# Two-layer graph network with slice attention and a top-two expert layer

A Trainium2 kernel in raw Bass, and a series of changes to it. Each change is traced through the code, then its result is given.

The kernel holds 3125 nodes as 25 tiles of 128 rows, sums over 50000 edges, applies slice attention, and routes each node to two of eight experts. Each phase is an `nc.Block()` in which the engines run side by side; a `Tally` pairs a semaphore with a base, so that `at(k)` names the k-th increment of the present phase and `close(k)` moves the base past it. Twelve semaphores start with one increment from Pool and a base of one. Degrees come from one-hot matmuls accumulated in `ps[0]` and `ps[1]` over 23 trips, and edge sums are gathered, added and scattered in `agg_out_dram`, 128 edges a trip for 391 trips. Expert inputs are scattered into `xs_dram`, 56 tiles pass in pairs through the chosen expert's matmuls, and each result leaves through one of the two slots of `sm2`.

## The inputs

The reference program's inputs, by name, type and shape:

~~~text
x: float32 [3125, 256]
src: int32 [50000]
dst: int32 [50000]
L0_gnn_W: float32 [256, 256]
L0_gnn_b: float32 [256]
L0_ffn_W_fx: float32 [256, 512]
L0_ffn_b_fx: float32 [512]
L0_ffn_W_x: float32 [256, 512]
L0_ffn_b_x: float32 [512]
L0_ffn_W_slice: float32 [64, 64]
L0_ffn_b_slice: float32 [64]
L0_ffn_W_q: float32 [64, 64]
L0_ffn_W_k: float32 [64, 64]
L0_ffn_W_v: float32 [64, 64]
L0_ffn_W_out: float32 [512, 256]
L0_ffn_b_out: float32 [256]
L0_ffn_temperature: float32 [1, 8, 1, 1]
L1_gnn_W1: float32 [256, 256]
L1_gnn_b1: float32 [256]
L1_gnn_W2: float32 [256, 256]
L1_gnn_b2: float32 [256]
L1_gnn_a: float32 [1]
L1_ffn_gate_w: float32 [256, 8]
L1_ffn_gate_b: float32 [8]
L1_ffn_W1: float32 [8, 256, 512]
L1_ffn_b1: float32 [8, 512]
L1_ffn_W2: float32 [8, 512, 256]
L1_ffn_b2: float32 [8, 256]
~~~

## The kernel

This version passes the check below. Parts that the changes do not touch are left out, as marked.

~~~python
from contextlib import ExitStack
import numpy as np
import concourse.bass as bass
from concourse import mybir
F32, F16, I32 = mybir.dt.float32, mybir.dt.float16, mybir.dt.int32
ALU, ACT, AX = mybir.AluOpType, mybir.ActivationFunctionType, mybir.AxisListType
P = 128
N, F, E = 3125, 256, 50000
NC = -(-N // P)
NP = NC * P
LAST = N - (NC - 1) * P
KF = F // P
ET = -(-E // P)
PAD_NODE = 4095
H, G, D = 8, 64, 64
INNER = H * D
NPAIR = INNER // P
X, HID = 8, 512
KH = HID // P
TILES = (2 * N + X * (P - 1)) // P
SLOTS = TILES * P
EPS = 1e-5
U = 5
class Tally:
    def __init__(self, nc, ctx, name):
        self.sem = ctx.enter_context(nc.semaphore(name))
        self.base = 0
    def at(self, k):
        return k + self.base
    def close(self, k):
        self.base += k
class Chain:
    def __init__(self, eng, tally):
        self.eng, self.tally, self.done, self.off = eng, tally, 0, 0
    def __call__(self, ins):
        self.done += 1
        ins.then_inc(self.tally.sem, 1)
        self.eng.wait_ge(self.tally.sem, self.tally.at(self.done + self.off))
    def enter(self, i, per):
        self.kept, self.per = self.done, per
        self.off = i * per
    def leave(self, trips):
        assert self.done - self.kept == self.per, (self.done - self.kept, self.per)
        self.done = self.kept + trips * self.per
        self.off = 0
def build(nc, x, src, dst, g0_w, g0_b, w_fx, b_fx, w_x, b_x, w_slice, b_slice, w_q, w_k, w_v,
# ... lines 47 to 49 left out
    with ctx:
        def sb(name, shape, dt=F32):
            return ctx.enter_context(nc.sbuf_tensor(name, shape, dt))
        def tally(name):
            return Tally(nc, ctx, name)
        def dram(name, shape, dt=F32):
            return nc.dram_tensor(name, shape, dt).ap()
        XR = sb("residual", [P, NC, F])
        Z = sb("normed", [P, NC, F + 4])
        SR = sb("agg_in_out", [P, 2 * NC * F])
        S = SR[:, 0:NC * F].rearrange("p (c f) -> p c f", f=F)
        R = SR[:, NC * F:2 * NC * F].rearrange("p (c f) -> p c f", f=F)
        WT = SR[:, :].rearrange("p (c k) -> p c k", k=INNER)
        BIG = sb("weights", [P, 2 * KH * X * F])
        XB = Z[:, :, :].rearrange("p c f -> p (c f)")[:, 0:X * (HID + F)]
# ... lines 65 to 88 left out
        sm2 = sb("expert_out", [P, 2, F])
        gix = sb("gix", [P, 4], I32)
        fix = sb("fix", [P, 4])
        ps = [ctx.enter_context(nc.psum_tensor(f"bank{k}", [P, 512], F32)) for k in range(8)]
        agg_in_dram = dram("agg_in_dram", (NP, F))
        agg_out_dram = dram("agg_out_dram", (NP, F))
        xs_dram = dram("slots_in", (SLOTS, F))
        ys_dram = dram("slots_out", (SLOTS, F))
        ld, ld2, st, cst, ch, chp, cha = (tally(n) for n in (
            "loaded", "loaded2", "stored", "constants", "dve_step", "pool_step", "act_step"))
        deg_lo, deg_hi, deg_mm, y_ready = (tally(n) for n in (
            "low_onehots", "high_onehots", "degree_tile_summed", "y_ready"))
        f_idx, f_row, f_eq, f_gx, f_ga, f_mm, f_add, f_put = (tally(n) for n in (
            "edge_ids_ready", "ids_in_row", "same_target", "sources_gathered", "sums_gathered",
            "targets_summed", "sums_added", "sums_scattered"))
        t_in, t_tr, t_cp, t_mm, t_out = (tally(n) for n in (
            "row_tile_ready", "transposed", "transpose_copied", "product_ready", "product_used"))
        m_tr, m_cp, m_mm, m_out = (tally(n) for n in (
            "slices_transposed", "slices_copied", "second_product", "second_used"))
        n_a, n_b = tally("third_product"), tally("third_used")
        ysem = [tally(f"tile_stored{k}") for k in range(2)]
        gate = tally("pool_gate")
        gs = [tally(f"gathered{k}") for k in range(12)]
        primed = (deg_mm, t_in, t_tr, t_cp, t_mm, t_out, m_tr, m_cp, m_mm, m_out, n_a, n_b)
        for t in primed:
            t.close(1)
        with nc.Block() as block:
            @block.gpsimd
            def _(pool):
                for t in primed:
                    pool.sem_inc(t.sem, 1)
                step = Chain(pool, chp)
                pool.memset(ones[:], 1.0)
                pool.memset(zeros[:], 0.0)
                pool.memset(ident[:], 0.0)
                pool.memset(before[:], 1.0)
                pool.memset(after[:], 1.0)
                pool.memset(valid[:], 1.0)
                pool.memset(Z[:, :, F:F + 4], 1.0)
                pool.memset(gix[:], 0)
                pool.iota(iota16[:], [[1, P]], base=0, channel_multiplier=0,
                          allow_small_or_imprecise_dtypes=True)
                step(pool.iota(lane[:], [[0, 1]], base=0, channel_multiplier=1,
# ... lines 132 to 143 left out
            def _(dve):
                nc.vector.memset(ed[:], PAD_NODE)
                nc.vector.memset(XR[:, NC - 1, :], 0.0).then_inc(cst.sem, 1)
# ... lines 147 to 166 left out
        EB = 17
# ... lines 168 to 173 left out
        trips = ET // EB
        assert trips * EB == ET
        with nc.Block() as block:
            @block.vector
            def _(dve):
                step = Chain(dve, ch)
                nc.vector.tensor_single_scalar(bits[:, 0], ed[:], P - 1, ALU.bitwise_and)
                nc.vector.tensor_copy(ids[:], ed[:])
                step(nc.vector.tensor_single_scalar(bits[:, 1], ed[:], 7, ALU.logical_shift_right))
                nc.vector.tensor_copy(lo, bits[:, 0])
                step(nc.vector.tensor_copy(hi, bits[:, 1]))
                with dve.Fori(0, trips) as i:
                    dve.wait_ge(deg_mm.sem, deg_mm.at(i))
                    for k in range(2):
                        nc.vector.tensor_tensor(
                            oh_lo[:, k], iota16[:, :].unsqueeze(1).to_broadcast([P, EB, P]),
                            lo[:, k, bass.ds(i * EB, EB)].unsqueeze(2).to_broadcast([P, EB, P]),
                            ALU.is_equal).then_inc(deg_lo.sem, 1)
                        nc.vector.tensor_tensor(
                            oh_hi[:, k], iota16[:, 0:NC].unsqueeze(1).to_broadcast([P, EB, NC]),
                            hi[:, k, bass.ds(i * EB, EB)].unsqueeze(2).to_broadcast([P, EB, NC]),
                            ALU.is_equal).then_inc(deg_hi.sem, 1)
                dve.wait_ge(deg_mm.sem, deg_mm.at(trips + 1))
                for k in range(2):
                    nc.vector.tensor_copy(deg[:, k, :], ps[k][:, 0:NC])
                step(nc.vector.tensor_scalar(dinv[:], ps[1][:, 0:NC], 1.0, None, ALU.add))
                step(nc.vector.tensor_scalar(inv[:], deg[:], 1.0, None, ALU.max))
                nc.vector.reciprocal(dinv[:], dinv[:])
                step(nc.vector.reciprocal(inv[:], inv[:]))
                step(nc.vector.tensor_scalar(deg[:], deg[:], 1.0, None, ALU.min))
                nc.vector.tensor_tensor(inv[:], inv[:], deg[:], ALU.mult).then_inc(y_ready.sem, 1)
                ch.close(step.done)
            @block.tensor
            def _(pe):
                for k in range(2):
                    nc.tensor.matmul(ps[k][:, 0:NC], zero16[:, 0:P], zero16[:, 0:NC], start=True, stop=False)
                with pe.Fori(0, trips) as i:
                    pe.wait_ge(deg_lo.sem, 2 * i + 2)
                    pe.wait_ge(deg_hi.sem, 2 * i + 2)
                    for k in range(2):
                        for t in range(EB):
                            last = nc.tensor.matmul(ps[k][:, 0:NC], oh_lo[:, k, t, :], oh_hi[:, k, t, :],
                                                    start=False, stop=False)
                    last.then_inc(deg_mm.sem, 1)
                for k in range(2):
                    last = nc.tensor.matmul(ps[k][:, 0:NC], zero16[:, 0:P], zero16[:, 0:NC],
                                            start=False, stop=True)
                last.then_inc(deg_mm.sem, 1)
            @block.scalar
            def _(act):
                act.wait_ge(y_ready.sem, 1)
                nc.scalar.activation(dinv[:], dinv[:], ACT.Sqrt).then_inc(y_ready.sem, 1)
        def row(t3, c):
            return t3[:, bass.ds(c, 1), 0:F].rearrange("p a f -> p (a f)")
        def normalise():
            with nc.Block() as block:
                @block.vector
                def _(dve):
                    step = Chain(dve, ch)
                    with dve.Fori(0, NC) as c:
                        nc.vector.bn_stats(bnbuf[:, bass.ds(c, 1), :].rearrange("p a f -> p (a f)"), row(XR, c)
                                           ).then_inc(t_out.sem, 1)
                    dve.wait_ge(t_out.sem, t_out.at(NC))
                    for c in range(NC):
                        last = nc.vector.bn_aggr(stats[:, c, :], bnbuf[:, c, :])
                    step(last)
                    step(nc.vector.tensor_scalar(rstd[:], stats[:, :, 1], EPS, None, ALU.add))
                    nc.vector.reciprocal(rstd[:], rstd[:]).then_inc(t_in.sem, 1)
                    dve.wait_ge(t_cp.sem, t_cp.at(1))
                    with dve.Fori(0, NC) as c:
# ... lines 244 to 251 left out
                def _(act):
                    act.wait_ge(t_in.sem, t_in.at(1))
                    nc.scalar.activation(rstd[:], rstd[:], ACT.Sqrt).then_inc(t_cp.sem, 1)
            t_in.close(1)
# ... lines 256 to 260 left out
                def _(dve):
                    step = Chain(dve, ch)
                    with dve.Fori(0, NC) as c:
                        one = bass.ds(c, 1)
                        nc.vector.tensor_scalar(
                            dst3[:, one, 0:F].rearrange("p a f -> p (a f)"),
                            src3[:, one, 0:F].rearrange("p a f -> p (a f)"),
                            scale[:, one] if scale is not None else 1.0, None, ALU.mult)
                    ch.close(step.done)
        def sum_over_edges(a, b):
            with nc.Block() as block:
                @block.sync
                def _(sp):
                    sp.dma_start(agg_in_dram.rearrange("(c p) f -> p c f", p=P), S).then_inc(st.sem, 16)
                    sp.wait_ge(st.sem, st.at(16))
                @block.gpsimd
                def _(pool):
                    for c in range(NC):
                        pool.dma_start(agg_out_dram[c * P:(c + 1) * P, :], zeros[:, 0:F]).then_inc(f_put.sem, 16)
                    pool.wait_ge(f_put.sem, f_put.at(16 * NC))
            st.close(16)
            f_put.close(16 * NC)
            with nc.Block() as block:
                @block.vector
                def _(dve):
                    step = Chain(dve, ch)
                    with dve.Fori(0, ET) as j:
                        step.enter(j, 4)
                        one = bass.ds(j, 1)
                        dve.wait_ge(f_put.sem, f_put.at(j * 16))
                        nc.vector.tensor_copy(fix[:, 0:1], ids[:, b, one])
                        nc.vector.tensor_scalar(gix[:, 0:1], ids[:, a, one], float(NP - 1), None, ALU.min)
                        nc.vector.tensor_scalar(gix[:, 1:2], ids[:, b, one], float(NP - 1), None, ALU.min)
                        step(nc.vector.tensor_copy(wk[:, 0, 0:P], ids[:, b, one].to_broadcast([P, P])))
                        dve.sem_inc(f_idx.sem, 1)
                        dve.wait_ge(f_row.sem, f_row.at(j + 1))
                        step(nc.vector.tensor_scalar(wk[:, 0, P:2 * P], ps[0][:, 0:P], fix[:, 0:1], None,
                                                     ALU.is_equal))
                        nc.vector.tensor_tensor(wn[:, 0, 0:P], wk[:, 0, P:2 * P], after[:], ALU.mult
                                                ).then_inc(f_eq.sem, 1)
                        dve.wait_ge(f_eq.sem, f_eq.at(j + 1))
                        step(nc.vector.tensor_reduce(fix[:, 1:2], wn[:, 0, 0:P], AX.X, ALU.add))
                        step(nc.vector.scalar_tensor_tensor(gix[:, 2:3], fix[:, 1:2], float(2 * PAD_NODE),
                                                            fix[:, 0:1], ALU.mult, ALU.add))
                        dve.wait_ge(f_ga.sem, f_ga.at(16 * (j + 1)))
                        dve.wait_ge(f_mm.sem, f_mm.at(j + 1))
                        nc.vector.tensor_tensor(tT[:, 0, :], tb[:, 1, :], ps[1][:, 0:F], ALU.add
                                                ).then_inc(f_add.sem, 1)
                    step.leave(ET)
                    ch.close(step.done)
                @block.tensor
                def _(pe):
                    with pe.Fori(0, ET) as j:
                        pe.wait_ge(f_idx.sem, f_idx.at(j + 1))
                        nc.tensor.matmul(ps[0][:, 0:P], wk[:, 0, 0:P], ident[:], start=True, stop=True
                                         ).then_inc(f_row.sem, 1)
                        pe.wait_ge(f_eq.sem, f_eq.at(j + 1))
                        pe.wait_ge(f_gx.sem, f_gx.at(16 * (j + 1)))
                        nc.tensor.matmul(ps[1][:, 0:F], wk[:, 0, P:2 * P], tb[:, 0, :], start=True, stop=True
                                         ).then_inc(f_mm.sem, 1)
                @block.gpsimd
                def _(pool):
                    limit = pool.to_reg(NP - 1)
                    with pool.Fori(0, ET) as j:
                        pool.wait_ge(f_idx.sem, f_idx.at(j + 1))
                        pool.sem_inc(gate.sem, 1)
                        pool.indirect_dma_start(
                            out=tb[:, 0, :], out_offset=None, in_=agg_in_dram,
                            in_offset=bass.IndirectOffsetOnAxis(ap=gix[:, 0:1], axis=0),
                            bounds_check=limit, oob_is_err=False).then_inc(f_gx.sem, 16)
                        pool.indirect_dma_start(
                            out=tb[:, 1, :], out_offset=None, in_=agg_out_dram,
                            in_offset=bass.IndirectOffsetOnAxis(ap=gix[:, 1:2], axis=0),
                            bounds_check=limit, oob_is_err=False).then_inc(f_ga.sem, 16)
                        pool.wait_ge(f_add.sem, f_add.at(j + 1))
                        pool.sem_inc(gate.sem, 1)
                        pool.indirect_dma_start(
                            out=agg_out_dram, in_=tT[:, 0, :], in_offset=None,
                            out_offset=bass.IndirectOffsetOnAxis(ap=gix[:, 2:3], axis=0),
                            bounds_check=limit, oob_is_err=False).then_inc(f_put.sem, 16)
                    pool.wait_ge(f_put.sem, f_put.at(16 * ET))
            for t, k in ((f_idx, ET), (f_row, ET), (f_eq, ET), (f_mm, ET), (f_add, ET),
                         (f_gx, 16 * ET), (f_ga, 16 * ET), (f_put, 16 * ET)):
                t.close(k)
            with nc.Block() as block:
                @block.sync
                def _(sp):
                    sp.dma_start(R, agg_out_dram.rearrange("(c p) f -> p c f", p=P)).then_inc(ld.sem, 16)
                    sp.wait_ge(ld.sem, ld.at(16))
            ld.close(16)
        def early(j):
            return -1 if j else 0
        def graph_product(kw, prepare, steps_in, consume, steps_out):
            with nc.Block() as block:
                @block.vector
                def _(dve):
                    step = Chain(dve, ch)
                    per = U * (steps_in + steps_out)
                    with dve.Fori(0, NC // U) as i:
                        step.enter(i, per)
                        for j in range(U):
                            n = i * U + j
                            dve.wait_ge(t_tr.sem, t_tr.at(n + early(j)))
                            prepare(dve, step, n, tb[:, j % 2, :])
                            dve.sem_inc(t_in.sem, 1)
                            dve.wait_ge(t_mm.sem, t_mm.at(n + 1))
                            consume(dve, step, n, ps[2 + j % 2][:, 0:F])
                            dve.sem_inc(t_out.sem, 1)
                    step.leave(NC // U)
                    ch.close(step.done)
                @block.scalar
                def _(act):
                    with act.Fori(0, NC // U) as i:
                        for j in range(U):
                            n = i * U + j
                            act.wait_ge(t_tr.sem, t_tr.at(n + 1))
                            act.wait_ge(t_mm.sem, t_mm.at(n + early(j)))
                            nc.scalar.copy(tT[:, j % 2, :], ps[j % 2][:, 0:F]).then_inc(t_cp.sem, 1)
                @block.tensor
                def _(pe):
                    with pe.Fori(0, NC // U) as i:
                        for j in range(U):
                            n = i * U + j
                            pe.wait_ge(t_in.sem, t_in.at(n + 1))
                            pe.wait_ge(t_cp.sem, t_cp.at(n + early(j)))
                            for k in range(KF):
                                last = nc.tensor.transpose(ps[j % 2][:, k * P:(k + 1) * P],
                                                           tb[:, j % 2, k * P:(k + 1) * P], ident[:])
                            last.then_inc(t_tr.sem, 1)
                            pe.wait_ge(t_cp.sem, t_cp.at(n + 1))
                            pe.wait_ge(t_out.sem, t_out.at(n + early(j)))
                            for k in range(KF):
                                last = nc.tensor.matmul(ps[2 + j % 2][:, 0:F], tT[:, j % 2, k * P:(k + 1) * P],
                                                        gw[:, kw, k, :], start=(k == 0), stop=(k == KF - 1))
                            last.then_inc(t_mm.sem, 1)
# ... lines 396 to 422 left out
            def _(sp):
                sp.wait_ge(cst.sem, cst.at(1))
                sp.dma_start(wx, w_x.rearrange("(k p) n -> p k n", p=P)).then_inc(ld.sem, 16)
                sp.dma_start(wfx, w_fx.rearrange("(k p) n -> p k n", p=P)).then_inc(ld.sem, 16)
                sp.dma_start(wo, w_out.rearrange("(t p) f -> p t f", p=P)).then_inc(ld.sem, 16)
                sp.dma_start(bfx, b_fx.partition_broadcast(P)).then_inc(ld.sem, 16)
                with nc.allow_non_contiguous_dma(reason="a bias as columns, once"):
                    sp.dma_start(bcol, b_x.rearrange("(t p) -> p t", p=P)).then_inc(ld.sem, 16)
                sp.dma_start(it, temperature.rearrange("a h b c -> (a h b c)").partition_broadcast(P)
                             ).then_inc(ld.sem, 16)
                sp.dma_start(bsl, b_slice.partition_broadcast(P)).then_inc(ld.sem, 16)
                for k, w in enumerate((w_slice, w_q, w_k, w_v)):
                    for h in range(2):
                        sp.dma_start(two[h * 64:h * 64 + 64, k, h * 64:h * 64 + 64], w).then_inc(ld.sem, 16)
                sp.wait_ge(ld.sem, ld.at(16 * 15))
            @block.gpsimd
            def _(pool):
                pool.memset(two, 0.0).then_inc(cst.sem, 1)
# ... lines 441 to 444 left out
            def _(pe):
                for t in range(NPAIR):
                    for k in range(KF):
                        last = nc.tensor.transpose(ps[t % 2][:, (2 * (t // 2) + k) * P:(2 * (t // 2) + k + 1) * P],
                                                   wx[:, k, t * P:(t + 1) * P], ident[:])
                last.then_inc(t_tr.sem, 1)
                pe.wait_ge(t_cp.sem, t_cp.at(1))
                for k in range(KF):
                    for t in range(NPAIR):
                        nc.tensor.matmul(ps[2 + k][:, t * P:(t + 1) * P], wxT[:, t, k * P:(k + 1) * P],
                                         two[:, 0, :], start=True, stop=True)
                for t in range(NPAIR):
                    last = nc.tensor.matmul(ps[4][:, t * P:(t + 1) * P], colb[:, t, :], two[:, 0, :],
                                            start=True, stop=True)
                last.then_inc(t_mm.sem, 1)
# ... lines 460 to 513 left out
            def _(act):
                with act.Fori(0, NC // U) as i:
                    for j in range(U):
                        n, b = i * U + j, j % 2
                        act.wait_ge(t_tr.sem, t_tr.at(n + 1))
                        act.wait_ge(t_mm.sem, t_mm.at(n + early(j)))
                        nc.scalar.copy(tT[:, b, :], ps[b][:, 0:F]).then_inc(t_cp.sem, 1)
                        act.wait_ge(m_mm.sem, m_mm.at(n + 1))
                        nc.scalar.activation(wk[:, b, :], wk[:, b, :], ACT.Exp).then_inc(m_out.sem, 1)
                        act.wait_ge(m_tr.sem, m_tr.at(n + 1))
                        nc.scalar.copy(WT[:, bass.ds(n, 1), :].rearrange("p a k -> p (a k)"), ps[b][:, :]
                                       ).then_inc(m_cp.sem, 1)
# ... lines 526 to 632 left out
            def _(act):
                act.wait_ge(m_mm.sem, m_mm.at(1))
                for t in range(NPAIR):
                    for h, r in halves:
                        nc.scalar.activation(att[r, t, r], ps[4][r, t * P + 64 * h:t * P + 64 * h + 64], ACT.Exp,
                                             bias=small[r, 1, t:t + 1], scale=float(D) ** -0.5,
                                             accum_out=small[r, 2, t:t + 1]).then_inc(m_out.sem, 1)
# ... lines 640 to 682 left out
            def _(act):
                with act.Fori(0, NC // U) as i:
                    for j in range(U):
                        n = i * U + j
                        act.wait_ge(t_mm.sem, t_mm.at(n + early(j)))
                        nc.scalar.copy(wn[:, j % 2, :], WT[:, bass.ds(n, 1), :].rearrange("p a k -> p (a k)")
                                       ).then_inc(t_in.sem, 1)
            @block.tensor
            def _(pe):
                with pe.Fori(0, NC // U) as i:
                    for j in range(U):
                        n = i * U + j
                        pe.wait_ge(t_in.sem, t_in.at(n + 1))
                        pe.wait_ge(t_out.sem, t_out.at(n + early(j)))
                        for t in range(NPAIR):
                            last = nc.tensor.matmul(ps[j % 2][:, 0:F], wn[:, j % 2, t * P:(t + 1) * P], om[:, t, :],
                                                    start=(t == 0), stop=(t == NPAIR - 1))
                        last.then_inc(t_mm.sem, 1)
            @block.vector
            def _(dve):
                step = Chain(dve, ch)
                with dve.Fori(0, NC // U) as i:
                    step.enter(i, U * 2)
                    for j in range(U):
                        n = i * U + j
                        dve.wait_ge(t_mm.sem, t_mm.at(n + 1))
                        step(nc.vector.tensor_tensor(wk[:, j % 2, 0:F], ps[j % 2][:, 0:F], bias[:, 1, :], ALU.add))
                        dve.sem_inc(t_out.sem, 1)
                        step(nc.vector.tensor_tensor(row(XR, n), row(XR, n), wk[:, j % 2, 0:F], ALU.add))
                step.leave(NC // U)
                ch.close(step.done)
# ... lines 714 to 766 left out
        with nc.Block() as block:
            @block.sync
            def _(sp):
                for k in range(KF):
                    sp.dma_start(w1[:, k], e_w1.rearrange("e (k p) n -> k p e n", p=P)[k]).then_inc(ld.sem, 16)
                for k in range(KH):
                    sp.dma_start(w2[:, k], e_w2.rearrange("e (k p) n -> k p e n", p=P)[k]).then_inc(ld.sem, 16)
                sp.dma_start(gwt, gate_w.rearrange("(k p) e -> p k e", p=P)).then_inc(ld2.sem, 16)
                sp.dma_start(gbb, gate_b.partition_broadcast(P)).then_inc(ld2.sem, 16)
                for t in range(TILES):
                    sp.dma_start(xs_dram[t * P:(t + 1) * P, :], zeros[:, 0:F]).then_inc(st.sem, 16)
                sp.wait_ge(st.sem, st.at(16 * TILES))
                sp.wait_ge(ld.sem, ld.at(16 * (KF + KH)))
                sp.wait_ge(ld2.sem, ld2.at(32))
            @block.gpsimd
            def _(pool):
                pool.iota(ie, [[1, X]], base=0, channel_multiplier=0, allow_small_or_imprecise_dtypes=True)
                pool.iota(tix, [[P, TILES]], base=0, channel_multiplier=0, allow_small_or_imprecise_dtypes=True)
# ... lines 785 to 787 left out
        with nc.Block() as block:
            @block.vector
            def _(dve):
                step = Chain(dve, ch)
                with dve.Fori(0, NC // U) as i:
                    step.enter(i, U)
                    for j in range(U):
                        n = i * U + j
                        dve.wait_ge(t_tr.sem, t_tr.at(n + early(j)))
                        nc.vector.tensor_copy(tb[:, j % 2, :], row(Z, n)).then_inc(t_in.sem, 1)
                        dve.wait_ge(t_mm.sem, t_mm.at(n + 1))
                        step(nc.vector.tensor_tensor(lg[:, bass.ds(n, 1), :].rearrange("p a e -> p (a e)"),
                                                     ps[2 + j % 2][:, 0:X], gbb, ALU.add))
                        dve.sem_inc(t_out.sem, 1)
                step.leave(NC // U)
                ch.close(step.done)
            @block.scalar
            def _(act):
                with act.Fori(0, NC // U) as i:
                    for j in range(U):
                        n = i * U + j
                        act.wait_ge(t_tr.sem, t_tr.at(n + 1))
                        act.wait_ge(t_mm.sem, t_mm.at(n + early(j)))
                        nc.scalar.copy(tT[:, j % 2, :], ps[j % 2][:, 0:F]).then_inc(t_cp.sem, 1)
            @block.tensor
            def _(pe):
                with pe.Fori(0, NC // U) as i:
                    for j in range(U):
                        n = i * U + j
                        pe.wait_ge(t_in.sem, t_in.at(n + 1))
                        pe.wait_ge(t_cp.sem, t_cp.at(n + early(j)))
                        for k in range(KF):
                            last = nc.tensor.transpose(ps[j % 2][:, k * P:(k + 1) * P],
                                                       tb[:, j % 2, k * P:(k + 1) * P], ident[:])
                        last.then_inc(t_tr.sem, 1)
                        pe.wait_ge(t_cp.sem, t_cp.at(n + 1))
                        pe.wait_ge(t_out.sem, t_out.at(n + early(j)))
                        for k in range(KF):
                            last = nc.tensor.matmul(ps[2 + j % 2][:, 0:X], tT[:, j % 2, k * P:(k + 1) * P],
                                                    gwt[:, k, :], start=(k == 0), stop=(k == KF - 1))
                        last.then_inc(t_mm.sem, 1)
# ... lines 829 to 833 left out
        with nc.Block() as block:
            @block.vector
            def _(dve):
# ... lines 837 to 853 left out
                    step(nc.vector.scalar_tensor_tensor(left, one, -2.0, left, ALU.mult, ALU.add))
                step(nc.vector.tensor_tensor(pick, one1, one2, ALU.add))
                step(nc.vector.tensor_tensor(pick, pick, over(valid[:]), ALU.mult))
                dve.sem_inc(t_in.sem, 1)
                dve.wait_ge(t_mm.sem, t_mm.at(1))
                nc.vector.tensor_copy(rank.rearrange("p c e -> p (c e)"), ps[0][:, 0:NC * X])
                step(nc.vector.tensor_copy(tot.rearrange("p (e c) -> p e c", e=X),
                                           ps[1][:, 0:NC * X].rearrange("p (c e) -> p e c", e=X)))
                for e in range(X):
                    at = slice(e * NC, (e + 1) * NC)
                    last = nc.vector.tensor_tensor_scan(cum[:, at], tot[:, at], tot[:, at], 0.0, ALU.add, ALU.bypass)
                step(last)
                step(nc.vector.tensor_copy(cnt, cum.rearrange("p (e c) -> p e c", e=X)[:, :, NC - 1]))
                step(nc.vector.tensor_tensor(cum, cum, tot, ALU.subtract))
                step(nc.vector.tensor_tensor(cmp, tix.unsqueeze(2).to_broadcast([P, TILES, X]),
                                             cnt.unsqueeze(1).to_broadcast([P, TILES, X]), ALU.is_lt))
                step(nc.vector.tensor_reduce(cnt, cmp.rearrange("p t e -> p e t"), AX.X, ALU.add))
                step(nc.vector.tensor_tensor_scan(basee, cnt, cnt, 0.0, ALU.add, ALU.bypass))
                step(nc.vector.tensor_scalar(tmp[:, 0, :], basee, float(P), None, ALU.mult))
                step(nc.vector.tensor_tensor(cmp, tix.unsqueeze(2).to_broadcast([P, TILES, X]),
                                             tmp[:, 0, :].unsqueeze(1).to_broadcast([P, TILES, X]), ALU.is_ge))
                step(nc.vector.tensor_reduce(tile_e, cmp, AX.X, ALU.add))
                step(nc.vector.tensor_scalar(tile_e, tile_e, float(X - 1), None, ALU.min))
                step(nc.vector.tensor_copy(tile_i, tile_e))
                step(nc.vector.tensor_tensor(basee, basee, cnt, ALU.subtract))
# ... lines 879 to 890 left out
            def _(act):
                act.wait_ge(t_in.sem, t_in.at(1))
                nc.scalar.activation(prob, lg, ACT.Exp).then_inc(t_cp.sem, 1)
            @block.tensor
            def _(pe):
                pe.wait_ge(t_in.sem, t_in.at(2))
                nc.tensor.matmul(ps[0][:, 0:NC * X], before[:], pick.rearrange("p c e -> p (c e)"), start=True, stop=True)
                nc.tensor.matmul(ps[1][:, 0:NC * X], ones[:], pick.rearrange("p c e -> p (c e)"), start=True, stop=True
                                 ).then_inc(t_mm.sem, 1)
        for t, k in ((t_in, 2), (t_cp, 1), (t_mm, 1)):
            t.close(k)
        with nc.Block() as block:
            @block.gpsimd
            def _(pool):
                for c in range(NC):
                    for k in range(2):
                        pool.indirect_dma_start(
                            out=xs_dram, in_=Z[:, c, 0:F], in_offset=None,
                            out_offset=bass.IndirectOffsetOnAxis(ap=slots_i[:, k, c:c + 1], axis=0),
                            bounds_check=SLOTS - 1, oob_is_err=False).then_inc(ysem[k].sem, 16)
                for k in range(2):
                    pool.wait_ge(ysem[k].sem, ysem[k].at(16 * NC))
        for t in ysem:
            t.close(16 * NC)
        with nc.Block() as block:
            @block.sync
            def _(sp):
                sp.dma_start(b1.rearrange("p e n -> p (e n)"), e_b1.rearrange("e n -> (e n)").partition_broadcast(P)).then_inc(ld.sem, 16)
                sp.dma_start(b2.rearrange("p e n -> p (e n)"), e_b2.rearrange("e n -> (e n)").partition_broadcast(P)).then_inc(ld.sem, 16)
                sp.wait_ge(ld.sem, ld.at(32))
        ld.close(32)
        UT = 2
        assert TILES % UT == 0
        hT = wk
        with nc.Block() as block:
            @block.sync
            def _(sp):
                with sp.Fori(0, TILES // UT) as i:
                    for j in range(UT):
                        n = i * UT + j
                        if j == 0:
                            sp.wait_ge(t_tr.sem, t_tr.at(n))
                        else:
                            sp.wait_ge(t_tr.sem, t_tr.at(n - 1))
                        sp.dma_start(tb[:, j, :], xs_dram[bass.ds(n * P, P), :]).then_inc((ld, ld2)[j].sem, 16)
            @block.tensor
            def _(pe):
                with pe.Fori(0, TILES // UT) as i:
                    for j in range(UT):
                        n = i * UT + j
                        pe.wait_ge((ld, ld2)[j].sem, (ld, ld2)[j].at(16 * i + 16))
                        pe.wait_ge(m_cp.sem, m_cp.at(n - j))
                        expert = pe.value_load(tile_i[0:1, bass.ds(n, 1)], min_val=0, max_val=X - 1)
                        for k in range(KF):
                            last = nc.tensor.transpose(ps[j][:, k * P:(k + 1) * P], tb[:, j, k * P:(k + 1) * P], ident[:])
                        last.then_inc(t_tr.sem, 1)
                        pe.wait_ge(t_cp.sem, t_cp.at(n + 1))
                        pe.wait_ge(t_out.sem, t_out.at(n - j))
                        for k in range(KF):
                            last = nc.tensor.matmul(ps[2 + j][:, :], tT[:, j, k * P:(k + 1) * P],
                                                    w1[:, k, bass.ds(expert, 1), :].rearrange("p a n -> p (a n)"),
                                                    start=(k == 0), stop=(k == KF - 1))
                        last.then_inc(t_mm.sem, 1)
                        pe.wait_ge(m_mm.sem, m_mm.at(n + 1))
                        for k in range(KH):
                            last = nc.tensor.transpose(ps[j][:, k * P:(k + 1) * P], wn[:, j, k * P:(k + 1) * P], ident[:])
                        last.then_inc(m_tr.sem, 1)
                        pe.wait_ge(m_cp.sem, m_cp.at(n + 1))
                        pe.wait_ge(n_b.sem, n_b.at(n - j))
                        for k in range(KH):
                            last = nc.tensor.matmul(ps[4 + j][:, 0:F], hT[:, j, k * P:(k + 1) * P],
                                                    w2[:, k, bass.ds(expert, 1), :].rearrange("p a n -> p (a n)"),
                                                    start=(k == 0), stop=(k == KH - 1))
                        last.then_inc(n_a.sem, 1)
            @block.vector
            def _(dve):
                with dve.Fori(0, TILES // UT) as i:
                    for j in range(UT):
                        n = i * UT + j
                        expert = dve.value_load(tile_i[0:1, bass.ds(n, 1)], min_val=0, max_val=X - 1)
                        dve.wait_ge(t_mm.sem, t_mm.at(n + 1))
                        dve.wait_ge(m_tr.sem, m_tr.at(n - j))
                        nc.vector.tensor_tensor(wn[:, j, :], ps[2 + j][:, :],
                                                b1[:, bass.ds(expert, 1), :].rearrange("p a n -> p (a n)"), ALU.add
                                                ).then_inc(t_out.sem, 1)
                        dve.wait_ge(m_tr.sem, m_tr.at(n + 1))
                        dve.wait_ge(n_a.sem, n_a.at(n - j))
                        nc.vector.tensor_copy(hT[:, j, :], ps[j][:, :]).then_inc(m_cp.sem, 1)
                        dve.wait_ge(n_a.sem, n_a.at(n + 1))
                        dve.wait_ge(ysem[j].sem, ysem[j].at(16 * i))
                        nc.vector.tensor_tensor(sm2[:, j, :], ps[4 + j][:, 0:F],
                                                b2[:, bass.ds(expert, 1), :].rearrange("p a n -> p (a n)"), ALU.add
                                                ).then_inc(n_b.sem, 1)
            @block.scalar
            def _(act):
                with act.Fori(0, TILES // UT) as i:
                    for j in range(UT):
                        n = i * UT + j
                        act.wait_ge(t_tr.sem, t_tr.at(n + 1))
                        act.wait_ge(t_mm.sem, t_mm.at(n - j))
                        nc.scalar.copy(tT[:, j, :], ps[j][:, 0:F]).then_inc(t_cp.sem, 1)
                        act.wait_ge(t_out.sem, t_out.at(n + 1))
                        nc.scalar.activation(wn[:, j, :], wn[:, j, :], ACT.Gelu).then_inc(m_mm.sem, 1)
            @block.gpsimd
            def _(pool):
                with pool.Fori(0, TILES // UT) as i:
                    for j in range(UT):
                        n = i * UT + j
                        pool.wait_ge(n_b.sem, n_b.at(n + 1))
                        pool.dma_start(ys_dram[bass.ds(n * P, P), :], sm2[:, j, :]).then_inc(ysem[j].sem, 16)
                for j in range(UT):
                    pool.wait_ge(ysem[j].sem, ysem[j].at(16 * (TILES // UT)))
        for t in (t_tr, t_cp, t_mm, t_out, m_mm, m_tr, m_cp, n_a, n_b):
            t.close(TILES)
        for t in (*ysem, ld, ld2):
            t.close(16 * (TILES // UT))
        oc4 = oc.rearrange("p (b k f) -> p b k f", k=2, f=F)
        NB = 12
        with nc.Block() as block:
            @block.gpsimd
            def _(pool):
                pool.memset(oc, 0.0).then_inc(chp.sem, 1)
                pool.wait_ge(chp.sem, chp.at(1))
                for c in range(NC):
                    if c >= NB:
                        pool.wait_ge(t_out.sem, t_out.at(c - NB + 1))
                    for k in range(2):
                        pool.indirect_dma_start(
                            out=oc4[:, c % NB, k, :], out_offset=None, in_=ys_dram,
                            in_offset=bass.IndirectOffsetOnAxis(ap=slots_i[:, k, c:c + 1], axis=0),
                            bounds_check=SLOTS - 1, oob_is_err=False).then_inc(gs[c % NB].sem, 16)
            @block.vector
            def _(dve):
                step = Chain(dve, ch)
                for c in range(NC):
                    dve.wait_ge(gs[c % NB].sem, 32 * (c // NB + 1))
                    step(nc.vector.scalar_tensor_tensor(XR[:, c, :], oc4[:, c % NB, 0, :], gk[:, 0, c:c + 1],
                                                        XR[:, c, :], ALU.mult, ALU.add))
                    step(nc.vector.scalar_tensor_tensor(XR[:, c, :], oc4[:, c % NB, 1, :], gk[:, 1, c:c + 1],
                                                        XR[:, c, :], ALU.mult, ALU.add))
                    dve.sem_inc(t_out.sem, 1)
                ch.close(step.done)
            @block.sync
            def _(sp):
                sp.wait_ge(t_out.sem, t_out.at(NC))
                sp.dma_start(out[0:(NC - 1) * P, :].rearrange("(c p) f -> p c f", p=P), XR[:, 0:NC - 1, :]).then_inc(st.sem, 16)
                sp.dma_start(out[(NC - 1) * P:N, :], XR[0:LAST, NC - 1, :]).then_inc(st.sem, 16)
                sp.wait_ge(st.sem, st.at(32))
_INS = ['x', 'src', 'dst', 'L0_gnn_W', 'L0_gnn_b', 'L0_ffn_W_fx', 'L0_ffn_b_fx', 'L0_ffn_W_x', 'L0_ffn_b_x',
        'L0_ffn_W_slice', 'L0_ffn_b_slice', 'L0_ffn_W_q', 'L0_ffn_W_k', 'L0_ffn_W_v', 'L0_ffn_W_out',
        'L0_ffn_b_out', 'L0_ffn_temperature', 'L1_gnn_W1', 'L1_gnn_b1', 'L1_gnn_W2', 'L1_gnn_b2', 'L1_gnn_a',
        'L1_ffn_gate_w', 'L1_ffn_gate_b', 'L1_ffn_W1', 'L1_ffn_b1', 'L1_ffn_W2', 'L1_ffn_b2']
def kernel(**inputs):
# ... lines 1044 to 1047 left out
    for name in _INS:
        a = np.ascontiguousarray(inputs[name])
        arrays[f"in_{name}"] = a
        args.append(nc.dram_tensor(f"in_{name}", a.shape, mybir.dt.from_np(a.dtype), kind="ExternalInput").ap())
    args.append(nc.dram_tensor("out_0", (N, F), F32, kind="ExternalOutput").ap())
# ... lines 1053 to 1056 left out
~~~

## The check

Each version is built for the chip and then run in the instruction-level simulator with its race detector on. The run must end, and the outputs must be finite and agree with the reference within bounds. A version can fail by a data race (a PSUM bank conflict among them), a semaphore race, a deadlock, NaN or inf, wrong values, a read of memory that it has not written, or a refusal by the build. The simulator fills memory that was never written with NaN and refuses most reads of bytes that still belong to an earlier tile.

## Change 1, to the kernel above

~~~diff
--- before.py
+++ after.py
@@ -98,9 +98,9 @@
             "loaded", "loaded2", "stored", "constants", "dve_step", "pool_step", "act_step"))
         deg_lo, deg_hi, deg_mm, y_ready = (tally(n) for n in (
             "low_onehots", "high_onehots", "degree_tile_summed", "y_ready"))
-        f_idx, f_row, f_eq, f_gx, f_ga, f_mm, f_add, f_put = (tally(n) for n in (
+        f_idx, f_row, f_eq, f_gx, f_ga, f_mm, f_add, f_put, f_zero = (tally(n) for n in (
             "edge_ids_ready", "ids_in_row", "same_target", "sources_gathered", "sums_gathered",
-            "targets_summed", "sums_added", "sums_scattered"))
+            "targets_summed", "sums_added", "sums_scattered", "sums_cleared"))
         t_in, t_tr, t_cp, t_mm, t_out = (tally(n) for n in (
             "row_tile_ready", "transposed", "transpose_copied", "product_ready", "product_used"))
         m_tr, m_cp, m_mm, m_out = (tally(n) for n in (
@@ -109,14 +109,9 @@
         ysem = [tally(f"tile_stored{k}") for k in range(2)]
         gate = tally("pool_gate")
         gs = [tally(f"gathered{k}") for k in range(12)]
-        primed = (deg_mm, t_in, t_tr, t_cp, t_mm, t_out, m_tr, m_cp, m_mm, m_out, n_a, n_b)
-        for t in primed:
-            t.close(1)
         with nc.Block() as block:
             @block.gpsimd
             def _(pool):
-                for t in primed:
-                    pool.sem_inc(t.sem, 1)
                 step = Chain(pool, chp)
                 pool.memset(ones[:], 1.0)
                 pool.memset(zeros[:], 0.0)
@@ -183,7 +178,7 @@
                 nc.vector.tensor_copy(lo, bits[:, 0])
                 step(nc.vector.tensor_copy(hi, bits[:, 1]))
                 with dve.Fori(0, trips) as i:
-                    dve.wait_ge(deg_mm.sem, deg_mm.at(i))
+                    dve.wait_ge(deg_mm.sem, i)
                     for k in range(2):
                         nc.vector.tensor_tensor(
                             oh_lo[:, k], iota16[:, :].unsqueeze(1).to_broadcast([P, EB, P]),
@@ -193,7 +188,7 @@
                             oh_hi[:, k], iota16[:, 0:NC].unsqueeze(1).to_broadcast([P, EB, NC]),
                             hi[:, k, bass.ds(i * EB, EB)].unsqueeze(2).to_broadcast([P, EB, NC]),
                             ALU.is_equal).then_inc(deg_hi.sem, 1)
-                dve.wait_ge(deg_mm.sem, deg_mm.at(trips + 1))
+                dve.wait_ge(deg_mm.sem, trips + 1)
                 for k in range(2):
                     nc.vector.tensor_copy(deg[:, k, :], ps[k][:, 0:NC])
                 step(nc.vector.tensor_scalar(dinv[:], ps[1][:, 0:NC], 1.0, None, ALU.add))
@@ -276,10 +271,10 @@
                 @block.gpsimd
                 def _(pool):
                     for c in range(NC):
-                        pool.dma_start(agg_out_dram[c * P:(c + 1) * P, :], zeros[:, 0:F]).then_inc(f_put.sem, 16)
-                    pool.wait_ge(f_put.sem, f_put.at(16 * NC))
+                        pool.dma_start(agg_out_dram[c * P:(c + 1) * P, :], zeros[:, 0:F]).then_inc(f_zero.sem, 16)
+                    pool.wait_ge(f_zero.sem, f_zero.at(16 * NC))
             st.close(16)
-            f_put.close(16 * NC)
+            f_zero.close(16 * NC)
             with nc.Block() as block:
                 @block.vector
                 def _(dve):
~~~

The change removes the starting increment and base of one from the twelve `primed` semaphores, compares `deg_mm` with plain counts, and moves the clearing of `agg_out_dram` from `f_put` to a new `f_zero`. Two things are to be checked: whether every wait on a formerly primed semaphore still names the producer's increment it needs, and whether the first gather from `agg_out_dram` follows all its clears.

`Tally.at(k)` returns `k + self.base`. `t.close(1)` gave each of the twelve a base of one and `pool.sem_inc(t.sem, 1)` gave it a count of one. Both go, so base and count start together at zero, and a wait written with `at` still asks for the same producer increment. On `deg_mm` the tensor engine adds one in each of 23 trips and one after the closing matmuls. Trip `i` waits for `i`, the matmuls of trips 0 to `i - 1`; `trips + 1` is 24, reached only by the closing increment.

Pool issues 25 clears of 16 on `f_zero` and waits for 400 above its base. The gathers from `agg_out_dram` are issued by Pool after that wait. The Trainium skill, "DMA: Bandwidth & Descriptors", says the full increment means the data has landed, and names a wait on the issuing engine as the ordering to use. `f_zero.close(16 * NC)` serves the next call. `f_put` now counts the edge scatters there, closed by `16 * ET`.

Verdict: it passes the check.

Result: the version passed the check.

## Change 2, on top of change 1

~~~diff
--- before.py
+++ after.py
@@ -271,10 +271,10 @@
                 @block.gpsimd
                 def _(pool):
                     for c in range(NC):
-                        pool.dma_start(agg_out_dram[c * P:(c + 1) * P, :], zeros[:, 0:F]).then_inc(f_zero.sem, 16)
-                    pool.wait_ge(f_zero.sem, f_zero.at(16 * NC))
+                        pool.dma_start(agg_out_dram[c * P:(c + 1) * P, :], zeros[:, 0:F]).then_inc(f_put.sem, 16)
+                    pool.wait_ge(f_put.sem, f_put.at(16 * NC))
             st.close(16)
-            f_zero.close(16 * NC)
+            f_put.close(16 * NC)
             with nc.Block() as block:
                 @block.vector
                 def _(dve):
@@ -902,11 +902,9 @@
                         pool.indirect_dma_start(
                             out=xs_dram, in_=Z[:, c, 0:F], in_offset=None,
                             out_offset=bass.IndirectOffsetOnAxis(ap=slots_i[:, k, c:c + 1], axis=0),
-                            bounds_check=SLOTS - 1, oob_is_err=False).then_inc(ysem[k].sem, 16)
-                for k in range(2):
-                    pool.wait_ge(ysem[k].sem, ysem[k].at(16 * NC))
-        for t in ysem:
-            t.close(16 * NC)
+                            bounds_check=SLOTS - 1, oob_is_err=False).then_inc(f_put.sem, 16)
+                pool.wait_ge(f_put.sem, f_put.at(16 * 2 * NC))
+        f_put.close(16 * 2 * NC)
         with nc.Block() as block:
             @block.sync
             def _(sp):
~~~

The change counts the clears of `agg_out_dram` on `f_put` again and counts both slot scatters into `xs_dram` on `f_put` under one wait, leaving `ysem` to the expert stores. Two things are to be checked: whether `f_put`'s base matches its increments through clears, edge loops and scatters, and whether waits on `ysem[j]` from base zero keep `sm2[:, j, :]` intact until its store has landed.

Each call of `sum_over_edges` puts 25 clears of 16 on `f_put`, waits for 400 above the base and closes 400. The edge loop scatters once in each of 391 trips; trip `j` waits for `f_put.at(j * 16)`, the scatters of trips 0 to `j - 1`, and the end waits for and closes 6256. Base and count thus agree after every call. The slot scatter issues 50 DMAs, `f_put.at(16 * 2 * NC)` asks for all 800 increments, and the close adds the same 800. No partial count reaches that wait.

In the expert loop Pool stores `sm2[:, j, :]` once a trip and adds 16 to `ysem[j]`, whose earlier increments and closes in the scatter block are both removed, leaving count and base at zero. Before rewriting the slot in trip `i`, the vector engine waits for `16 * i`, the full count of the `i` stores issued from it. The next store waits for `n_b.at(n + 1)`, given by that rewrite, so it cannot add to the count early.

Verdict: it passes the check.

Result: the version passed the check.

## Change 3, on top of change 2

~~~diff
--- before.py
+++ after.py
@@ -271,10 +271,10 @@
                 @block.gpsimd
                 def _(pool):
                     for c in range(NC):
-                        pool.dma_start(agg_out_dram[c * P:(c + 1) * P, :], zeros[:, 0:F]).then_inc(f_put.sem, 16)
-                    pool.wait_ge(f_put.sem, f_put.at(16 * NC))
+                        pool.dma_start(agg_out_dram[c * P:(c + 1) * P, :], zeros[:, 0:F]).then_inc(f_zero.sem, 16)
+                    pool.wait_ge(f_zero.sem, f_zero.at(16 * NC))
             st.close(16)
-            f_put.close(16 * NC)
+            f_zero.close(16 * NC)
             with nc.Block() as block:
                 @block.vector
                 def _(dve):
~~~

The change counts the DMAs that clear `agg_out_dram` on `f_zero` instead of `f_put`, in the increment, the wait and the close. Two things are to be checked: whether the first trip's wait at `f_put.at(j * 16)` leaves the edge loop ordered after every clear, and whether `f_put`'s base equals its increments at each later edge loop and at the `xs_dram` scatter.

Pool issues 25 clears, each adding 16 to `f_zero`, and waits for `f_zero.at(16 * NC)`, 400 above the base, which needs all 25 complete. In trip 0 `f_put.at(0)` is the base itself, already reached, so that wait holds nothing back. It does not have to: the vector engine's part of the trip touches `ids`, `fix`, `gix`, `wk`, `wn`, `after`, `tb`, `tT`, `ps[0]` and `ps[1]`, while every access to `agg_out_dram` in the loop is an indirect DMA issued by Pool. Those stand after Pool's own `f_zero` wait, so each gather and scatter follows every clear. `f_zero.close(16 * NC)` makes the next call wait for its own 400.

On `f_put` a call now adds 391 scatters of 16, and the list of closes adds `16 * ET`, the same 6256. Pool waits for `f_put.at(16 * ET)` before the block ends, so base and count are equal when the next call's trip `j` asks for `f_put.at(j * 16)`. They are equal again at the slot scatter, whose 50 DMAs give the 800 that it waits for and closes.

Verdict: it passes the check.

Result: the version passed the check.

## Change 4, to the kernel above

~~~diff
--- before.py
+++ after.py
@@ -907,11 +907,9 @@
                         pool.indirect_dma_start(
                             out=xs_dram, in_=Z[:, c, 0:F], in_offset=None,
                             out_offset=bass.IndirectOffsetOnAxis(ap=slots_i[:, k, c:c + 1], axis=0),
-                            bounds_check=SLOTS - 1, oob_is_err=False).then_inc(ysem[k].sem, 16)
-                for k in range(2):
-                    pool.wait_ge(ysem[k].sem, ysem[k].at(16 * NC))
-        for t in ysem:
-            t.close(16 * NC)
+                            bounds_check=SLOTS - 1, oob_is_err=False).then_inc(f_put.sem, 16)
+                pool.wait_ge(f_put.sem, f_put.at(16 * 2 * NC))
+        f_put.close(16 * 2 * NC)
         with nc.Block() as block:
             @block.sync
             def _(sp):
~~~

The change counts both slot scatters into `xs_dram` on `f_put` with one wait for `16 * 2 * NC`, and removes their increments, waits and closes on `ysem`. Two things are to be checked: whether the single `f_put` wait covers every scatter before the expert loop loads `xs_dram`, and whether `ysem[j]`, now counted from zero there, holds each rewrite of `sm2[:, j, :]` until its store has landed.

Neither `f_put` nor `ysem` is among the twelve in `primed`, so both start with count and base at zero. Each call of `sum_over_edges` adds 400 to `f_put` for clears and 6256 for scatters, waits for both amounts and closes both, leaving base and count equal. The slot scatter then issues two DMAs for each of 25 tiles, 800 increments, and `f_put.at(16 * 2 * NC)` is met only when all 50 have completed. That wait is Pool's last instruction in its block. The loads of `xs_dram` stand two blocks later, and so follow every scatter.

With the scatter's use of `ysem` gone, both its increments and its closes are gone, and `ysem[j].at(16 * i)` is simply `16 * i`. Pool stores slot `j` once a trip, so the vector engine in trip `i` needs the full count of all `i` earlier stores before it writes `sm2[:, j, :]`. Store `i` is issued after `n_b.at(n + 1)`, which that write signals, so no later store can fill the count.

Verdict: it passes the check.

Result: the version passed the check.

## Change 5, to the kernel above

~~~diff
--- before.py
+++ after.py
@@ -193,7 +193,7 @@
                             oh_hi[:, k], iota16[:, 0:NC].unsqueeze(1).to_broadcast([P, EB, NC]),
                             hi[:, k, bass.ds(i * EB, EB)].unsqueeze(2).to_broadcast([P, EB, NC]),
                             ALU.is_equal).then_inc(deg_hi.sem, 1)
-                dve.wait_ge(deg_mm.sem, deg_mm.at(trips + 1))
+                dve.wait_ge(deg_mm.sem, trips + 1)
                 for k in range(2):
                     nc.vector.tensor_copy(deg[:, k, :], ps[k][:, 0:NC])
                 step(nc.vector.tensor_scalar(dinv[:], ps[1][:, 0:NC], 1.0, None, ALU.add))
~~~

The change makes the vector engine's wait after the degree loop compare `deg_mm` with `trips + 1` instead of `deg_mm.at(trips + 1)`, leaving the priming and the loop's own wait unchanged. Two things are to be checked: whether the reads of `ps[0]` and `ps[1]` follow the closing matmuls with `stop=True`, and whether they follow the accumulation of the last trip's `oh_lo` and `oh_hi`.

`deg_mm` stands at one from Pool's starting increment. The tensor engine adds one in each of 23 trips, which makes 24, and one more on the second of the two closing matmuls, which makes 25. The wait now asks for `trips + 1`, 24, so the last trip's increment meets it while both closing matmuls may still be ahead. The vector engine's copy of `ps[0][:, 0:NC]` into `deg[:, 0, :]` is then unordered against the closing matmul that writes the same columns of `ps[0]`; `ps[1]` stands open in the same way, one copy later. The closing operands both come from `zero16`, yet the values are beside the point. The Trainium skill, "PSUM — Partial Sum Buffer", says that a TensorE write and a VectorE read on one bank and quadrant at once collide, and the read can return wrong data.

For the last trip, 24 needs all 23 trip increments. Matmuls complete in program order, so the accumulation of its `oh_lo` and `oh_hi` has finished. Only the closing pair is uncovered, and the copy from `ps[0]` races with it.

Verdict: it fails with a data race.

Result: the version failed with a data race.

~~~text
PsumBankConflict: PSUM bank conflict (core 0): DVE READ(bank0) and the earlier PE WRITE(bank0) both use PSUM bank 0, partitions 0-31, and nothing orders them: the earlier instruction is PE instruction #785 and engine DVE is only synchronized with PE instructions through #784. Two engines may not access one 2048-byte PSUM bank within the same 32-partition quadrant at the same time, reads included and whether or not their bytes overlap (here partitions 0-127 on PE and 0-127 on DVE): the bank is one single-ported RAM per partition and the hardware does not arbitrate. On trn2 the NEFF runs to completion and NRT reports TRAINIUM_NC_ERROR_TYPE_PSUM_COLLISION (NRT_EXEC_COMPLETED_WITH_ERR, code 1004), a colliding read can return corrupted data and a colliding Activation or DVE write is mostly dropped; measured for every pairing of a PE write, an Activation read or write and a DVE read or write in one block, clean across quadrants and across banks. Order the two with a semaphore wait, or put them on different banks. (neuron-cc's scheduler fences such pairs, in a pass concourse does not run; Tile serializes the accesses to each PSUM bank.)
[cut]
~~~
